# Two gated cross-attentions, an iterated expert FFN and a top-2 MoE

A Trainium2 kernel in Tile, and a series of changes to it. Each change is traced through the code, then its result is given.

The kernel handles 2048 tokens in four blocks of 512 and runs four stages in turn: multi-head cross-attention, an iterated expert update, a single-head cross-attention, and a top-2 mixture of experts. TensorE does matmuls and transposes into PSUM, ScalarE does activations and many copies out of PSUM, and VectorE and GpSimd do the elementwise work, with each attention row's maximum subtracted before its exponential. The residual stream lives in tag `x` of `resid`, six slots of 2 KiB, and `const` keeps the context, its transpose and the shared weights. The first two stages each have their own SBUF and PSUM pools, the last two share theirs, and all are closed when their stages end; SBUF has about 208 KiB usable per partition (the Trainium skill, "SBUF — State Buffer"). Order between engines comes from dependencies tracked per tile, and a slot is reused once all accesses to its former tile are done.

## The inputs

The reference program's inputs, by name, type and shape:

~~~text
x: float32 [8, 256, 128]
ctx_1024: float32 [8, 256, 128]
g_xattn: float32 [2]
g_ffn: float32 [2]
L0_xattn_Wq: float32 [128, 128]
L0_xattn_bq: float32 [128]
L0_xattn_Wk: float32 [128, 128]
L0_xattn_bk: float32 [128]
L0_xattn_Wv: float32 [128, 128]
L0_xattn_bv: float32 [128]
L0_xattn_Wo: float32 [128, 128]
L0_xattn_bo: float32 [128]
L0_ffn_integration_weight: float32 [128]
L0_ffn_mu: float32 [128]
L0_ffn_router_w1: float32 [128, 32]
L0_ffn_router_b1: float32 [32]
L0_ffn_router_w2: float32 [32, 8]
L0_ffn_router_b2: float32 [8]
L0_ffn_halt_w1: float32 [128, 32]
L0_ffn_halt_b1: float32 [32]
L0_ffn_halt_w2: float32 [32, 1]
L0_ffn_halt_b2: float32 [1]
L0_ffn_expert_w1: float32 [8, 256, 64]
L0_ffn_expert_b1: float32 [8, 64]
L0_ffn_expert_w2: float32 [8, 64, 384]
L0_ffn_expert_b2: float32 [8, 384]
L0_ffn_shared_w1: float32 [256, 64]
L0_ffn_shared_b1: float32 [64]
L0_ffn_shared_w2: float32 [64, 384]
L0_ffn_shared_b2: float32 [384]
L0_ffn_shared_weight: float32 []
L0_ffn_refine_w1: float32 [128, 256]
L0_ffn_refine_b1: float32 [256]
L0_ffn_refine_w2: float32 [256, 128]
L0_ffn_refine_b2: float32 [128]
L1_ffn_Wr: float32 [128, 8]
L1_ffn_br: float32 [8]
L1_ffn_W1: float32 [8, 128, 512]
L1_ffn_b1: float32 [8, 512]
L1_ffn_W2: float32 [8, 128, 512]
L1_ffn_b2: float32 [8, 512]
L1_ffn_W3: float32 [8, 512, 128]
L1_ffn_b3: float32 [8, 128]
~~~

## The kernel

This version passes the check below.

~~~python
import math
from contextlib import ExitStack
import concourse.bass as bass
import concourse.tile as tile
from concourse import mybir
from concourse.masks import make_identity
from concourse._compat import with_exitstack
F32 = mybir.dt.float32
BF16 = mybir.dt.bfloat16
AF = mybir.ActivationFunctionType
ALU = mybir.AluOpType
AX = mybir.AxisListType
PSUM = bass.MemoryType.PSUM
P = 128
D = 128
S = 256
NB = 8
TB = 512
NBLK = NB * S // TB
TT = TB // P
H = 16
HD = 8
HP = 32
NG = 4
E = 8
DFF = 512
FC = DFF // P
EPS = 1e-5
DT = 0.1
LOW = -3.0e38
COLS = {}
ROWS = {}
def _lay(table, *items):
    at = 0
    for name, n in items:
        table[name] = (at, at + n)
        at += n
    return at
NCOL = _lay(
    COLS, ("bq", 4), ("bk", 4), ("hid", 5), ("sb2", 3), ("mu", 1), ("rfb1", 2),
    ("b1", E * FC), ("b2", E * FC), ("b3", E),
)
NROW = _lay(
    ROWS, ("gates", 5), ("halt_b2", 1), ("router_b2", 8), ("br", 8), ("rev", 8),
    ("bv", D), ("bo", D), ("rfb2", D), ("iw", D),
)
@with_exitstack
def flamingo_kernel(ctx: ExitStack, tc: tile.TileContext, a: dict, out: bass.AP):
    nc = tc.nc
    xd = a["x"].rearrange("b s d -> (b s) d").rearrange("(n t p) d -> n p t d", p=P, t=TT)
    cd = a["ctx"].rearrange("b s d -> (b s) d").rearrange("(n t p) d -> n p t d", p=P, t=TT)
    od = out.rearrange("b s d -> (b s) d").rearrange("(n t p) d -> n p t d", p=P, t=TT)
    const = ctx.enter_context(tc.tile_pool(name="const", bufs=1))
    resid = ctx.enter_context(tc.tile_pool(name="resid", bufs=6))
    small = ctx.enter_context(tc.tile_pool(name="small", bufs=3))
    attn0 = ctx.enter_context(ExitStack())
    awp = attn0.enter_context(tc.tile_pool(name="a_w", bufs=1))
    def load(name, shape, src=None, pool=const):
        t = pool.tile(shape, F32, tag=name, name=name)
        nc.sync.dma_start(t, a[name] if src is None else src)
        return t
    xs, ctok = [], []
    for n in range(NBLK):
        xt = resid.tile([P, TT, D], F32, tag="x", name=f"x0_{n}")
        nc.sync.dma_start(xt, xd[n])
        xs.append(xt)
        ct = const.tile([P, TT, D], F32, tag=f"ctok{n}", name=f"ctok{n}")
        nc.scalar.dma_start(ct, cd[n])
        ctok.append(ct)
        if n == 0:
            wqk = load("wqk", [P, 2, NG, P], pool=awp)
            wvo = load("wvo", [P, 2, D], pool=awp)
            colt = load("cols", [P, NCOL])
            rowt = load("rows", [P, NROW], a["rows"].partition_broadcast(P))
    w1 = load("w1", [P, 2, 5, P])
    w2s = load("w2s", [P, 3 * D + E])
    ew2 = load("ew2", [P, 4, 3 * D])
    b2sel = load("b2sel", [32, 2, 3 * D])
    sel = load("sel", [32, 10, P])
    rfw1 = load("rfw1", [P, 2 * D])
    rfw2 = load("rfw2", [P, 2, D])
    def col(name, i=0, n=1):
        at = COLS[name][0] + i
        return colt[:, at : at + n]
    def row(name):
        return rowt[:, ROWS[name][0] : ROWS[name][1]]
    ident = const.tile([P, P], F32, tag="ident", name="ident")
    make_identity(nc, ident)
    neghalf = const.tile([P, TT], F32, tag="neghalf", name="neghalf")
    nc.gpsimd.memset(neghalf, -0.5)
    tg = const.tile([P, 4], F32, tag="tg", name="tg")
    nc.scalar.activation(tg, row("gates")[:, 0:4], AF.Tanh)
    swt = const.tile([P, 3], F32, tag="swt", name="swt")
    nc.scalar.activation(swt[:, 0:1], row("gates")[:, 4:5], AF.Tanh, scale=0.5)
    nc.vector.tensor_scalar(swt[:, 1:2], swt[:, 0:1], 0.5, 0.5, ALU.mult, ALU.add)
    hnsw = const.tile([P, 2], F32, tag="hnsw", name="hnsw")
    nc.vector.tensor_scalar(hnsw[:, 0:1], swt[:, 0:1], -0.25, 0.25, ALU.mult, ALU.add)
    nc.vector.tensor_scalar(hnsw[:, 1:2], swt[:, 0:1], 0.25, -0.25, ALU.mult, ALU.add)
    sb2h = const.tile([P, 3], F32, tag="sb2h", name="sb2h")
    nc.vector.tensor_scalar(sb2h, col("sb2", 0, 3), 0.5, None, ALU.mult)
    hb2h = const.tile([P, 1], F32, tag="hb2h", name="hb2h")
    nc.vector.tensor_scalar(hb2h, row("halt_b2"), 0.5, None, ALU.mult)
    csw = const.tile([P, TB], F32, tag="csw", name="csw")
    nc.gpsimd.memset(csw, 1.0)
    nc.vector.tensor_scalar(csw, csw, swt[:, 1:2], None, ALU.mult)
    def bcast(ap, n):
        return ap.unsqueeze(1).to_broadcast([ap.shape[0], n, ap.shape[1]])
    def layernorm(src, pool, tag, name):
        stats = small.tile([P, TT, 6], F32, tag="stats", name=f"st_{name}")
        mv = small.tile([P, TT, 2], F32, tag="mv", name=f"mv_{name}")
        for t in range(TT):
            nc.vector.bn_stats(stats[:, t, :], src[:, t, :])
            nc.vector.bn_aggr(mv[:, t, :], stats[:, t, :])
        rstd = small.tile([P, TT], F32, tag="rstd", name=f"rs_{name}")
        nc.gpsimd.tensor_scalar(rstd, mv[:, :, 1], EPS, None, ALU.add)
        nc.gpsimd.tensor_tensor(rstd, rstd, neghalf, ALU.pow)
        dst = pool.tile([P, TT, D], F32, tag=tag, name=f"{tag}_{name}")
        for t in range(TT):
            nc.vector.tensor_scalar(
                dst[:, t, :], src[:, t, :], mv[:, t, 0:1], rstd[:, t : t + 1],
                ALU.subtract, ALU.mult,
            )
        return dst
    def transposed(src, psp, pool, tag, name):
        ps = psp.tile([P, TB], F32, tag="ps", name=f"pt_{tag}_{name}")
        for t in range(TT):
            nc.tensor.transpose(ps[:, t * P : (t + 1) * P], src[:, t, :], ident)
        dst = pool.tile([P, TB], F32, tag=tag, name=f"{tag}_{name}")
        nc.scalar.copy(dst, ps)
        return dst
    def top2(logits, oh0, oh1, pool, name):
        shape = [P, TT, E]
        m = pool.tile([P, 4, TT], F32, tag="tk_m", name=f"tkm_{name}")
        q = pool.tile(shape, F32, tag="tk_q", name=f"tkq_{name}")
        rest = pool.tile(shape, F32, tag="tk_r", name=f"tkr_{name}")
        rev = bcast(row("rev"), TT)
        def wide(v):
            return v.unsqueeze(2).to_broadcast(shape)
        left = logits
        for k, oh in enumerate((oh0, oh1)):
            nc.vector.tensor_reduce(m[:, 2 * k, :], left, AX.X, ALU.max)
            nc.vector.tensor_tensor(q, left, wide(m[:, 2 * k, :]), ALU.is_equal)
            nc.vector.tensor_tensor(q, q, rev, ALU.mult)
            nc.vector.tensor_reduce(m[:, 2 * k + 1, :], q, AX.X, ALU.max)
            nc.vector.tensor_tensor(oh, q, wide(m[:, 2 * k + 1, :]), ALU.is_equal)
            if k == 0:
                nc.vector.tensor_scalar(rest, oh, LOW, None, ALU.mult)
                nc.vector.tensor_tensor(rest, rest, logits, ALU.add)
                left = rest
        th = pool.tile([P, TT], F32, tag="tk_t", name=f"tkt_{name}")
        nc.vector.tensor_tensor(th, m[:, 0, :], m[:, 2, :], ALU.subtract)
        nc.scalar.activation(th, th, AF.Tanh, scale=0.5)
        return th
    ctxT = []
    with tc.tile_pool(name="ps_c", bufs=2, space=PSUM) as psc:
        for n in range(NBLK):
            ctxT.append(transposed(ctok[n], psc, const, f"ctxT{n}", "c"))
    with attn0 as st:
        sb = st.enter_context(tc.tile_pool(name="a_sb", bufs=2))
        pexp = st.enter_context(tc.tile_pool(name="a_p", bufs=4))
        pss = st.enter_context(tc.tile_pool(name="a_sc", bufs=2, space=PSUM))
        psp = st.enter_context(tc.tile_pool(name="a_ps", bufs=4, space=PSUM))
        vaugs, mts = [], []
        for i in range(2):
            v = sb.tile([P, 2, H, HP], F32, tag=f"vaug{i}", name=f"vaug{i}", bufs=1)
            nc.gpsimd.memset(v, 0.0)
            nc.gpsimd.memset(v[:, :, :, HD : HD + 1], 1.0)
            vaugs.append(v)
        for i in range(4):
            m = sb.tile([P, 2, P], F32, tag=f"mt{i}", name=f"mt{i}", bufs=1)
            nc.gpsimd.memset(m, 0.0)
            mts.append(m)
        kms = []
        for i, eng in enumerate((nc.vector, nc.gpsimd)):
            m = sb.tile([P, NG, 4, TB], F32, tag=f"km{i}", name=f"km{i}", bufs=1)
            eng.memset(m, 0.0)
            kms.append(m)
        for n in range(NBLK):
            xn = layernorm(xs[n], sb, "xn", f"a{n}")
            xnT = transposed(xn, psp, sb, "xnT", f"a{n}")
            qT = sb.tile([P, NG, TB], F32, tag="qT", name=f"qT_{n}")
            km = kms[n % 2]
            for g in range(NG):
                ps = psp.tile([P, TB], F32, tag="ps", name=f"pq_{n}_{g}")
                nc.tensor.matmul(ps, wqk[:, 0, g, :], xnT, start=True, stop=True)
                nc.vector.tensor_scalar(qT[:, g, :], ps, col("bq", g), None, ALU.add)
                ps = psp.tile([P, TB], F32, tag="ps", name=f"pk_{n}_{g}")
                nc.tensor.matmul(ps, wqk[:, 1, g, :], ctxT[n], start=True, stop=True)
                for j in range(4):
                    r = slice(HP * j, HP * (j + 1))
                    nc.scalar.activation(
                        km[r, g, j, :], ps[r, :], AF.Identity, bias=col("bk", g)[r, :]
                    )
            x1 = resid.tile([P, TT, D], F32, tag="x", name=f"x1_{n}")
            xb = sb.tile([P, TT, D], F32, tag="xb", name=f"xb_{n}")
            nc.vector.scalar_tensor_tensor(
                xb, bcast(row("bo"), TT), tg[:, 0:1], xs[n], ALU.mult, ALU.add
            )
            for hb in range(2):
                b = 2 * n + hb
                o = hb * S
                vaug = vaugs[b % 2]
                for kt in range(2):
                    ps = psp.tile([P, TB], F32, tag="ps", name=f"pv_{b}_{kt}")
                    nc.tensor.matmul(
                        ps[:, :D], ctxT[n][:, o + kt * P : o + (kt + 1) * P], wvo[:, 0, :],
                        start=True, stop=True,
                    )
                    nc.vector.tensor_tensor(
                        vaug[:, kt, :, 0:HD],
                        ps[:, :D].rearrange("p (h c) -> p h c", c=HD),
                        row("bv").rearrange("p (h c) -> p h c", c=HD),
                        ALU.add,
                    )
                avs = sb.tile([P, NG, S], F32, tag="avs", name=f"avs_{b}")
                for g in range(NG):
                    mt = mts[(b * NG + g) % 4]
                    mtv = mt.rearrange("p q (j c) -> p q j c", c=HP)
                    for jp in range(2):
                        sc = pss.tile([P, 2, TB], F32, tag="sc", name=f"s1_{b}_{g}_{jp}")
                        for qt in range(2):
                            nc.tensor.matmul(
                                sc[:, qt, :].rearrange("p (j k) -> p j k", j=2),
                                qT[:, g, o + qt * P : o + (qt + 1) * P],
                                km[:, g, 2 * jp : 2 * jp + 2, o : o + S],
                                start=True, stop=True,
                            )
                        nc.vector.tensor_reduce(
                            mtv[:, :, 2 * jp : 2 * jp + 2, HD],
                            sc.rearrange("p q (j k) -> p q j k", j=2),
                            AX.X, ALU.max, negate=True,
                        )
                    ps = psp.tile([P, TB], F32, tag="ps", name=f"pm_{b}_{g}")
                    for qt in range(2):
                        nc.tensor.transpose(ps[:, qt * P : (qt + 1) * P], mt[:, qt, :], ident)
                    q2 = sb.tile([P, S], F32, tag="q2", name=f"q2_{b}_{g}", bufs=3)
                    nc.vector.tensor_tensor(q2, qT[:, g, o : o + S], ps[:, :S], ALU.add)
                    pav = psp.tile([P, TB], F32, tag="ps", name=f"pav_{b}_{g}")
                    for jp in range(2):
                        sc = pss.tile([P, 2, TB], F32, tag="sc", name=f"s2_{b}_{g}_{jp}")
                        for j2 in range(2):
                            for kt in range(2):
                                nc.tensor.matmul(
                                    sc[:, j2, kt * S : (kt + 1) * S],
                                    km[:, g, 2 * jp + j2, o + kt * P : o + (kt + 1) * P],
                                    q2,
                                    start=True, stop=True,
                                )
                        pe = pexp.tile([P, 2, TB], F32, tag="pe", name=f"pe_{b}_{g}_{jp}")
                        nc.scalar.activation(pe, sc, AF.Exp, scale=1.0 / math.sqrt(HD))
                        for j2 in range(2):
                            j = 2 * jp + j2
                            for kt in range(2):
                                nc.tensor.matmul(
                                    pav[HP * j : HP * (j + 1), :S],
                                    vaug[:, kt, NG * g + j, :],
                                    pe[:, j2, kt * S : (kt + 1) * S],
                                    start=(kt == 0), stop=(kt == 1),
                                )
                    nc.vector.tensor_copy(avs[:, g, :], pav[:, :S])
                at = sb.tile([P, 2, D], F32, tag="at", name=f"at_{b}")
                for qt in range(2):
                    ps = psp.tile([P, TB], F32, tag="ps", name=f"po_{b}_{qt}")
                    for g in range(NG):
                        nc.tensor.transpose(
                            ps[:, g * P : (g + 1) * P], avs[:, g, qt * P : (qt + 1) * P], ident
                        )
                    pv = ps.rearrange("p (h c) -> p h c", c=HP)
                    rec = small.tile([P, H], F32, tag="rec", name=f"rec_{b}_{qt}")
                    nc.vector.reciprocal(rec, pv[:, :, HD])
                    nc.vector.tensor_tensor(
                        at[:, qt, :].rearrange("p (h c) -> p h c", c=HD),
                        pv[:, :, 0:HD],
                        rec.unsqueeze(2).to_broadcast([P, H, HD]),
                        ALU.mult,
                    )
                ps = psp.tile([P, TB], F32, tag="ps", name=f"pat_{b}")
                for qt in range(2):
                    nc.tensor.transpose(ps[:, qt * P : (qt + 1) * P], at[:, qt, :], ident)
                atT = sb.tile([P, S], F32, tag="atT", name=f"atT_{b}")
                nc.scalar.copy(atT, ps[:, :S])
                py = psp.tile([P, TB], F32, tag="ps", name=f"py_{b}")
                for qt in range(2):
                    nc.tensor.matmul(
                        py[:, qt * P : (qt + 1) * P], atT[:, qt * P : (qt + 1) * P],
                        wvo[:, 1, :], start=True, stop=True,
                    )
                nc.vector.scalar_tensor_tensor(
                    x1[:, 2 * hb : 2 * hb + 2, :],
                    py[:, :S].rearrange("p (t d) -> p t d", d=D),
                    tg[:, 0:1],
                    xb[:, 2 * hb : 2 * hb + 2, :],
                    ALU.mult, ALU.add,
                )
            xs[n] = x1
    with ExitStack() as st:
        sb = st.enter_context(tc.tile_pool(name="b_sb", bufs=2))
        psp = st.enter_context(tc.tile_pool(name="b_ps", bufs=8, space=PSUM))
        def start_block(n):
            s = {"n": n}
            s["xf"] = layernorm(xs[n], sb, "xf", f"b{n}")
            s["x"] = transposed(s["xf"], psp, sb, "xT0", f"b{n}")
            s["v"] = None
            return s
        def hidden(s, it):
            n = s["n"]
            h = sb.tile([P, 5, TB], F32, tag="h", name=f"h_{n}_{it}")
            for c in (4, 0, 1, 2, 3):
                ps = psp.tile([P, TB], F32, tag="ps", name=f"ph_{n}_{it}_{c}")
                nc.tensor.matmul(ps, w1[:, 0, c, :], s["x"], start=True, stop=it == 0)
                if it:
                    nc.tensor.matmul(ps, w1[:, 1, c, :], s["v"], start=False, stop=True)
                nc.scalar.activation(h[:, c, :], ps, AF.Gelu, bias=col("hid", c))
            s["h"] = h
            ps = psp.tile([P, TB], F32, tag="ps", name=f"phalt_{n}_{it}")
            nc.tensor.matmul(ps, w2s[64:96, 0:P], h[64:96, 4, :], start=True, stop=True)
            halt = sb.tile([P, TB], F32, tag="halt", name=f"halt_{n}_{it}")
            nc.scalar.activation(halt, ps, AF.Tanh, bias=hb2h, scale=0.5)
            nc.gpsimd.tensor_scalar(halt, halt, 0.5, 0.5, ALU.mult, ALU.add)
            s["halt"] = halt
            xmn = sb.tile([P, TB], F32, tag="xmn", name=f"xmn_{n}_{it}")
            nc.vector.tensor_scalar(xmn, s["x"], -1.0, col("mu"), ALU.mult, ALU.add)
            s["xmn"] = xmn
        def route(s):
            n, h = s["n"], s["h"]
            ps = psp.tile([P, TB], F32, tag="ps", name=f"prt_{n}")
            for t in range(TT):
                nc.tensor.matmul(
                    ps[:, t * E : (t + 1) * E], h[96:128, 4, t * P : (t + 1) * P],
                    w2s[96:128, 3 * D : 3 * D + E], start=True, stop=True,
                )
            lg = sb.tile([P, TT, E], F32, tag="lg", name=f"lg_{n}")
            nc.vector.tensor_tensor(
                lg, ps[:, : TT * E].rearrange("p (t e) -> p t e", e=E),
                bcast(row("router_b2"), TT), ALU.add,
            )
            rt = sb.tile([P, TT, 32], F32, tag="rt", name=f"rt_{n}")
            nc.gpsimd.memset(rt, 0.0)
            th = top2(lg, rt[:, :, 0:E], rt[:, :, E : 2 * E], sb, f"b{n}")
            nc.vector.tensor_scalar(
                rt[:, :, 16], th, hnsw[:, 0:1], hnsw[:, 0:1], ALU.mult, ALU.add
            )
            nc.vector.tensor_scalar(
                rt[:, :, 17], th, hnsw[:, 1:2], hnsw[:, 0:1], ALU.mult, ALU.add
            )
            ps = psp.tile([P, TB], F32, tag="ps", name=f"prT_{n}")
            for t in range(TT):
                nc.tensor.transpose(ps[0:32, t * P : (t + 1) * P], rt[:, t, :], ident)
            rtT = sb.tile([32, TB], F32, tag="rtT", name=f"rtT_{n}")
            nc.scalar.copy(rtT, ps[0:32, :])
            s["rtT"] = rtT
            masks = sb.tile([P, 8, TB], BF16, tag="masks", name=f"masks_{n}")
            cw = sb.tile([P, 3, TB], F32, tag="cw", name=f"cw_{n}")
            nc.gpsimd.tensor_copy(cw[:, 0, :], csw)
            for i in range(10):
                ps = psp.tile([P, TB], F32, tag="ps", name=f"pmk_{n}_{i}")
                nc.tensor.matmul(ps, sel[:, i, :], rtT, start=True, stop=True)
                if i < 8:
                    nc.vector.tensor_copy(masks[:, i, :], ps)
                else:
                    nc.scalar.copy(cw[:, i - 7, :], ps)
            s["masks"], s["cw"] = masks, cw
        def control(s, it):
            n, h = s["n"], s["h"]
            hm0 = sb.tile([P, 4, TB], F32, tag="hm", name=f"hm_{n}_{it}")
            nc.vector.tensor_tensor(hm0, h[:, 0:4, :], s["masks"][:, 0:4, :], ALU.mult)
            nc.gpsimd.tensor_tensor(
                h[:, 0:4, :], h[:, 0:4, :], s["masks"][:, 4:8, :], ALU.mult
            )
            shape = [P, 3, TB]
            relu = sb.tile(shape, F32, tag="relu", name=f"relu_{n}_{it}")
            absb = sb.tile(shape, F32, tag="absb", name=f"absb_{n}_{it}")
            tgt = sb.tile(shape, F32, tag="tgt", name=f"tgt_{n}_{it}")
            tat = None
            if it:
                tat = sb.tile(shape, F32, tag="tat", name=f"tat_{n}_{it}")
            for i in range(3):
                for m in (0, 1, 2) if it else (1, 2):
                    mc = slice(m * D, (m + 1) * D)
                    ps = psp.tile([P, TB], F32, tag="ps", name=f"pc_{n}_{it}_{i}_{m}")
                    if i == 0:
                        nc.tensor.matmul(ps, w2s[0:64, mc], h[0:64, 4, :], start=True, stop=True)
                    else:
                        hm = hm0 if i == 1 else h
                        for c in range(4):
                            nc.tensor.matmul(
                                ps, ew2[:, c, mc], hm[:, c, :], start=(c == 0), stop=False
                            )
                        nc.tensor.matmul(
                            ps, b2sel[:, i - 1, mc], s["rtT"], start=False, stop=True
                        )
                    if m == 1:
                        bias = col("sb2", 1) if i == 0 else 0.0
                        nc.scalar.activation(absb[:, i, :], ps, AF.Abs, bias=bias)
                        nc.vector.tensor_scalar(relu[:, i, :], ps, bias, 0.0, ALU.add, ALU.max)
                    else:
                        bias = sb2h[:, m : m + 1] if i == 0 else 0.0
                        dst = tgt if m == 2 else tat
                        nc.scalar.activation(dst[:, i, :], ps, AF.Tanh, bias=bias, scale=0.5)
            s["relu"], s["absb"], s["tg"], s["ta"] = relu, absb, tgt, tat
        def softplus(s):
            nc.scalar.activation(s["absb"], s["absb"], AF.Exp, scale=-1.0)
            nc.scalar.activation(s["absb"], s["absb"], AF.Ln, bias=1.0)
            nc.gpsimd.tensor_tensor(s["relu"], s["relu"], s["absb"], ALU.add)
        def update(s, it):
            n = s["n"]
            vn, g = s["relu"], s["tg"]
            nc.vector.tensor_tensor(vn, vn, bcast(s["xmn"], 3), ALU.mult)
            if it:
                vh = sb.tile([P, TB], F32, tag="xg", name=f"vh_{n}")
                nc.gpsimd.tensor_scalar(vh, s["v"], 0.5, 0.0, ALU.mult, ALU.add)
                nc.vector.scalar_tensor_tensor(
                    s["ta"], s["ta"], 1.0, bcast(vh, 3), ALU.add, ALU.mult
                )
                nc.gpsimd.tensor_tensor(vn, vn, s["ta"], ALU.add)
            nc.vector.tensor_tensor(vn, vn, s["cw"], ALU.mult)
            nc.vector.scalar_tensor_tensor(g, g, 1.0, vn, ALU.add, ALU.mult)
            xg = sb.tile([P, TB], F32, tag="xg", name=f"xg_{n}_{it}")
            nc.gpsimd.tensor_tensor(xg, g[:, 0, :], g[:, 1, :], ALU.add)
            nc.gpsimd.tensor_tensor(xg, xg, g[:, 2, :], ALU.add)
            nc.vector.scalar_tensor_tensor(
                xg, xg, 0.5 * DT, s["halt"], ALU.mult, ALU.mult
            )
            xT = sb.tile([P, TB], F32, tag="xT", name=f"xT_{n}_{it}", bufs=3)
            nc.vector.tensor_tensor(xT, s["x"], xg, ALU.add)
            s["x"] = xT
            if it == 0:
                v = sb.tile([P, TB], F32, tag="v", name=f"v_{n}")
                nc.gpsimd.tensor_tensor(v, vn[:, 0, :], vn[:, 1, :], ALU.add)
                nc.gpsimd.tensor_tensor(v, v, vn[:, 2, :], ALU.add)
                nc.vector.tensor_tensor(v, v, s["halt"], ALU.mult)
                s["v"] = v
        def refine(s):
            n = s["n"]
            hr = sb.tile([P, 2, TB], F32, tag="hm", name=f"hr_{n}")
            for c in range(2):
                ps = psp.tile([P, TB], F32, tag="ps", name=f"phr_{n}_{c}")
                nc.tensor.matmul(ps, rfw1[:, c * P : (c + 1) * P], s["x"], start=True, stop=True)
                nc.scalar.activation(hr[:, c, :], ps, AF.Gelu, bias=col("rfb1", c))
            ps = psp.tile([P, TB], F32, tag="ps", name=f"prf_{n}")
            for t in range(TT):
                for c in range(2):
                    nc.tensor.matmul(
                        ps[:, t * P : (t + 1) * P], hr[:, c, t * P : (t + 1) * P],
                        rfw2[:, c, :], start=(c == 0), stop=(c == 1),
                    )
            y = sb.tile([P, TT, D], F32, tag="xg", name=f"y_{n}")
            nc.vector.tensor_tensor(
                y, ps.rearrange("p (t d) -> p t d", d=D), bcast(row("rfb2"), TT), ALU.add
            )
            nc.gpsimd.tensor_tensor(y, y, bcast(row("iw"), TT), ALU.mult)
            nc.gpsimd.tensor_tensor(y, y, s["xf"], ALU.add)
            x2 = resid.tile([P, TT, D], F32, tag="x", name=f"x2_{n}")
            nc.vector.scalar_tensor_tensor(x2, y, tg[:, 2:3], xs[n], ALU.mult, ALU.add)
            xs[n] = x2
        for half in range(NBLK // 2):
            blocks = [start_block(2 * half + i) for i in range(2)]
            for it in range(2):
                for s in blocks:
                    hidden(s, it)
                    if it == 0:
                        route(s)
                for s in blocks:
                    control(s, it)
                for s in blocks:
                    softplus(s)
                for s in blocks:
                    update(s, it)
            for s in blocks:
                refine(s)
    with ExitStack() as st:
        wp = st.enter_context(tc.tile_pool(name="d_w", bufs=1))
        wgt = []
        for name, shape in (
            ("W1", [P, E, DFF]), ("W2", [P, E, DFF]), ("W3", [P, E, FC, D]),
        ):
            wgt.append(wp.tile(shape, F32, tag=name, name=name))
        for e in range(E):
            nc.sync.dma_start(wgt[0][:, e, :], a["W1"][e])
            nc.sync.dma_start(wgt[1][:, e, :], a["W2"][e])
            nc.sync.dma_start(wgt[2][:, e], a["W3"][e].rearrange("(c p) d -> p c d", p=P))
        W1, W2, W3 = wgt
        wr = load("wr", [P, E], pool=wp)
        sele = load("sele", [E, E, P], pool=wp)
        sb = st.enter_context(tc.tile_pool(name="d_sb", bufs=2))
        psp = st.enter_context(tc.tile_pool(name="d_ps", bufs=8, space=PSUM))
        for n in range(NBLK):
            xn = layernorm(xs[n], sb, "xn", f"c{n}")
            xnT = transposed(xn, psp, sb, "xnT", f"c{n}")
            x3 = resid.tile([P, TT, D], F32, tag="x", name=f"x3_{n}")
            for hb in range(2):
                b = 2 * n + hb
                o = hb * S
                sc = psp.tile([P, TB], F32, tag="ps", name=f"cs_{b}")
                for qt in range(2):
                    nc.tensor.matmul(
                        sc[:, qt * S : (qt + 1) * S], xnT[:, o + qt * P : o + (qt + 1) * P],
                        ctxT[n][:, o : o + S], start=True, stop=True,
                    )
                nm = small.tile([P, 2], F32, tag="nm", name=f"nm_{b}")
                nc.vector.tensor_reduce(
                    nm, sc.rearrange("p (q k) -> p q k", q=2), AX.X, ALU.max, negate=True
                )
                pe = sb.tile([P, 2, S], F32, tag="pe", name=f"cpe_{b}")
                sm = small.tile([P, 2], F32, tag="sm", name=f"sm_{b}")
                for qt in range(2):
                    nc.scalar.activation(
                        pe[:, qt, :], sc[:, qt * S : (qt + 1) * S], AF.Exp,
                        bias=nm[:, qt : qt + 1], accum_out=sm[:, qt : qt + 1],
                    )
                ps = psp.tile([P, TB], F32, tag="ps", name=f"cpt_{b}")
                for kt in range(2):
                    for qt in range(2):
                        nc.tensor.transpose(
                            ps[:, kt * S + qt * P : kt * S + (qt + 1) * P],
                            pe[:, qt, kt * P : (kt + 1) * P], ident,
                        )
                pT = sb.tile([P, 2, S], F32, tag="pT", name=f"pT_{b}")
                nc.vector.tensor_copy(pT, ps.rearrange("p (k q) -> p k q", k=2))
                po = psp.tile([P, TB], F32, tag="ps", name=f"cpo_{b}")
                for qt in range(2):
                    for kt in range(2):
                        nc.tensor.matmul(
                            po[:, qt * P : (qt + 1) * P], pT[:, kt, qt * P : (qt + 1) * P],
                            ctok[n][:, 2 * hb + kt, :], start=(kt == 0), stop=(kt == 1),
                        )
                rs = small.tile([P, 2], F32, tag="rs", name=f"crs_{b}")
                nc.vector.reciprocal(rs, sm)
                nc.vector.tensor_scalar(rs, rs, tg[:, 1:2], None, ALU.mult)
                for qt in range(2):
                    nc.vector.scalar_tensor_tensor(
                        x3[:, 2 * hb + qt, :], po[:, qt * P : (qt + 1) * P],
                        rs[:, qt : qt + 1], xs[n][:, 2 * hb + qt, :], ALU.mult, ALU.add,
                    )
            xs[n] = x3
        for n in range(NBLK):
            xn = layernorm(xs[n], sb, "xn", f"d{n}")
            xnT = transposed(xn, psp, sb, "dxT", f"d{n}")
            ps = psp.tile([P, TB], F32, tag="ps", name=f"dr_{n}")
            for t in range(TT):
                nc.tensor.matmul(
                    ps[:, t * E : (t + 1) * E], xnT[:, t * P : (t + 1) * P], wr,
                    start=True, stop=True,
                )
            lg = sb.tile([P, TT, E], F32, tag="lg", name=f"dlg_{n}")
            nc.vector.tensor_tensor(
                lg, ps[:, : TT * E].rearrange("p (t e) -> p t e", e=E),
                bcast(row("br"), TT), ALU.add,
            )
            oh = sb.tile([P, 2, TT, E], F32, tag="oh", name=f"oh_{n}")
            th = top2(lg, oh[:, 0], oh[:, 1], sb, f"d{n}")
            ws = sb.tile([P, 2, TT], F32, tag="ws", name=f"ws_{n}")
            nc.vector.tensor_scalar(ws[:, 0, :], th, 0.5, 0.5, ALU.mult, ALU.add)
            nc.vector.tensor_scalar(ws[:, 1, :], th, -0.5, 0.5, ALU.mult, ALU.add)
            nc.vector.tensor_tensor(
                oh, oh, ws.unsqueeze(3).to_broadcast([P, 2, TT, E]), ALU.mult
            )
            cw = sb.tile([P, TT, E], F32, tag="cwt", name=f"cwt_{n}")
            nc.vector.tensor_tensor(cw, oh[:, 0], oh[:, 1], ALU.add)
            ps = psp.tile([P, TB], F32, tag="ps", name=f"dcT_{n}")
            for t in range(TT):
                nc.tensor.transpose(ps[0:E, t * P : (t + 1) * P], cw[:, t, :], ident)
            cwT = sb.tile([E, TB], F32, tag="cwT", name=f"cwT_{n}")
            nc.scalar.copy(cwT, ps[0:E, :])
            acc = sb.tile([P, TB], F32, tag="acc", name=f"acc_{n}")
            for e in range(E):
                ps = psp.tile([P, TB], F32, tag="ps", name=f"dcw_{n}_{e}")
                nc.tensor.matmul(ps, sele[:, e, :], cwT, start=True, stop=True)
                cwe = sb.tile([P, TB], F32, tag="cwe", name=f"cwe_{n}_{e}")
                nc.scalar.copy(cwe, ps)
                hg = sb.tile([P, FC, TB], F32, tag="hg", name=f"hg_{n}_{e}")
                for c in range(FC):
                    i = e * FC + c
                    fc = slice(c * P, (c + 1) * P)
                    pa = psp.tile([P, TB], F32, tag="ps", name=f"da_{n}_{i}")
                    nc.tensor.matmul(pa, W1[:, e, fc], xnT, start=True, stop=True)
                    pb = psp.tile([P, TB], F32, tag="ps", name=f"db_{n}_{i}")
                    nc.tensor.matmul(pb, W2[:, e, fc], xnT, start=True, stop=True)
                    nc.scalar.activation(hg[:, c, :], pa, AF.Silu, bias=col("b1", i))
                    nc.vector.scalar_tensor_tensor(
                        hg[:, c, :], pb, col("b2", i), hg[:, c, :], ALU.add, ALU.mult
                    )
                po = psp.tile([P, TB], F32, tag="ps", name=f"do_{n}_{e}")
                for c in range(FC):
                    nc.tensor.matmul(
                        po, W3[:, e, c, :], hg[:, c, :], start=(c == 0), stop=(c == FC - 1)
                    )
                dst = acc if e == 0 else cwe
                nc.vector.scalar_tensor_tensor(
                    dst, po, col("b3", e), cwe, ALU.add, ALU.mult
                )
                if e:
                    nc.gpsimd.tensor_tensor(acc, acc, cwe, ALU.add)
            ps = psp.tile([P, TB], F32, tag="ps", name=f"dT_{n}")
            for t in range(TT):
                nc.tensor.transpose(
                    ps[:, t * P : (t + 1) * P], acc[:, t * P : (t + 1) * P], ident
                )
            x4 = sb.tile([P, TT, D], F32, tag="x4", name=f"x4_{n}")
            nc.vector.scalar_tensor_tensor(
                x4, ps.rearrange("p (t d) -> p t d", d=D), tg[:, 3:4], xs[n],
                ALU.mult, ALU.add,
            )
            nc.sync.dma_start(od[n], x4)
def _layout(i):
    import numpy as np
    f = np.float32
    def heads(w):
        o = np.zeros((NG, 4, HP) + w.shape[1:], f)
        o[:, :, :HD] = w.reshape((NG, 4, HD) + w.shape[1:])
        return o
    def put(dst, table, name, v):
        dst[..., table[name][0] : table[name][1]] = v
    g = {k: np.asarray(v) for k, v in i.items()}
    a = {"x": g["x"], "ctx": g["ctx_1024"]}
    wqk = np.zeros((D, 2, NG, P), f)
    for k, name in enumerate(("L0_xattn_Wq", "L0_xattn_Wk")):
        wqk[:, k] = heads(g[name]).reshape(NG, P, D).transpose(2, 0, 1)
    a["wqk"] = wqk
    a["wvo"] = np.stack([g["L0_xattn_Wv"].T, g["L0_xattn_Wo"].T], 1)
    cols = np.zeros((P, NCOL), f)
    bk = heads(g["L0_xattn_bk"])
    bk[:, :, HD] = 1.0
    put(cols, COLS, "bq", heads(g["L0_xattn_bq"]).reshape(NG, P).T)
    put(cols, COLS, "bk", bk.reshape(NG, P).T)
    hid = np.concatenate([
        g["L0_ffn_expert_b1"].reshape(-1), g["L0_ffn_shared_b1"], g["L0_ffn_halt_b1"],
        g["L0_ffn_router_b1"],
    ])
    put(cols, COLS, "hid", hid.reshape(5, P).T)
    put(cols, COLS, "sb2", g["L0_ffn_shared_b2"].reshape(3, D).T)
    put(cols, COLS, "mu", g["L0_ffn_mu"][:, None])
    put(cols, COLS, "rfb1", g["L0_ffn_refine_b1"].reshape(2, D).T)
    put(cols, COLS, "b1", g["L1_ffn_b1"].reshape(E * FC, P).T)
    put(cols, COLS, "b2", g["L1_ffn_b2"].reshape(E * FC, P).T)
    put(cols, COLS, "b3", g["L1_ffn_b3"].T)
    a["cols"] = cols
    rows = np.zeros((NROW,), f)
    put(rows, ROWS, "gates", np.concatenate([
        g["g_xattn"], g["g_ffn"], g["L0_ffn_shared_weight"].reshape(1),
    ]))
    put(rows, ROWS, "halt_b2", g["L0_ffn_halt_b2"])
    put(rows, ROWS, "router_b2", g["L0_ffn_router_b2"])
    put(rows, ROWS, "br", g["L1_ffn_br"])
    put(rows, ROWS, "rev", np.arange(E, 0, -1))
    put(rows, ROWS, "bv", g["L0_xattn_bv"])
    put(rows, ROWS, "bo", g["L0_xattn_bo"])
    put(rows, ROWS, "rfb2", g["L0_ffn_refine_b2"])
    put(rows, ROWS, "iw", g["L0_ffn_integration_weight"])
    a["rows"] = rows
    w1 = np.zeros((D, 2, 5 * P), f)
    ew1 = g["L0_ffn_expert_w1"].transpose(1, 0, 2).reshape(2, D, E * 64)
    w1[:, :, : E * 64] = ew1.transpose(1, 0, 2)
    w1[:, :, 512:576] = g["L0_ffn_shared_w1"].reshape(2, D, 64).transpose(1, 0, 2)
    w1[:, 0, 576:608] = g["L0_ffn_halt_w1"]
    w1[:, 0, 608:640] = g["L0_ffn_router_w1"]
    a["w1"] = w1.reshape(D, 2, 5, P)
    w2s = np.zeros((P, 3 * D + E), f)
    w2s[0:64, : 3 * D] = g["L0_ffn_shared_w2"]
    w2s[64:96, :P] = g["L0_ffn_halt_w2"]
    w2s[96:128, 3 * D :] = g["L0_ffn_router_w2"]
    a["w2s"] = w2s
    a["ew2"] = g["L0_ffn_expert_w2"].reshape(4, P, 3 * D).transpose(1, 0, 2)
    b2sel = np.zeros((32, 2, 3 * D), f)
    sel = np.zeros((32, 10, P), f)
    for k in range(2):
        b2sel[k * E : (k + 1) * E, k] = g["L0_ffn_expert_b2"]
        for e in range(E):
            sel[k * E + e, k * 4 + e // 2, (e % 2) * 64 : (e % 2 + 1) * 64] = 1.0
        sel[16 + k, 8 + k] = 1.0
    a["b2sel"], a["sel"] = b2sel, sel
    a["rfw1"] = g["L0_ffn_refine_w1"]
    a["rfw2"] = g["L0_ffn_refine_w2"].reshape(2, P, D).transpose(1, 0, 2)
    a["wr"] = g["L1_ffn_Wr"]
    sele = np.zeros((E, E, P), f)
    sele[np.arange(E), np.arange(E)] = 1.0
    a["sele"] = sele
    for name in ("W1", "W2", "W3"):
        a[name] = g["L1_ffn_" + name]
    return {k: np.ascontiguousarray(v) for k, v in a.items()}
def kernel(**inputs):
    import concourse.bacc as _bacc
    import concourse.tile as _tile
    from concourse.bass_utils import run_bass_kernel_spmd as _run
    nc = _bacc.Bacc("TRN2", target_bir_lowering=False, num_devices=1)
    arrays, args = {}, {}
    for name, v in _layout(inputs).items():
        arrays[f"in_{name}_dram"] = v
        args[name] = nc.dram_tensor(
            f"in_{name}_dram", v.shape, mybir.dt.from_np(v.dtype), kind="ExternalInput"
        ).ap()
    o = nc.dram_tensor("out_0_dram", (NB, S, D), F32, kind="ExternalOutput").ap()
    with _tile.TileContext(nc) as tc:
        flamingo_kernel(tc, args, o)
    r = _run(nc, [arrays], core_ids=[0])
    return r.results[0]["out_0_dram"]
~~~

## The check

Each version is built for the chip and then run in the instruction-level simulator with its race detector on. The run must end, and the outputs must be finite and agree with the reference within bounds. A version can fail by a data race (a PSUM bank conflict among them), a semaphore race, a deadlock, NaN or inf, wrong values, a read of memory that it has not written, or a refusal by the build. The simulator fills memory that was never written with NaN and refuses most reads of bytes that still belong to an earlier tile. Tile gives a tile its slot at its first write; tiles of one tag take their slots in the order in which the code first writes them, while other ready work may be reordered; a deadlock over slots is found when the kernel is built.

## Change 1, to the kernel above

~~~diff
--- before.py
+++ after.py
@@ -170,27 +170,18 @@
             m = sb.tile([P, 2, P], F32, tag=f"mt{i}", name=f"mt{i}", bufs=1)
             nc.gpsimd.memset(m, 0.0)
             mts.append(m)
-        kms = []
-        for i, eng in enumerate((nc.vector, nc.gpsimd)):
-            m = sb.tile([P, NG, 4, TB], F32, tag=f"km{i}", name=f"km{i}", bufs=1)
-            eng.memset(m, 0.0)
-            kms.append(m)
         for n in range(NBLK):
             xn = layernorm(xs[n], sb, "xn", f"a{n}")
             xnT = transposed(xn, psp, sb, "xnT", f"a{n}")
-            qT = sb.tile([P, NG, TB], F32, tag="qT", name=f"qT_{n}")
-            km = kms[n % 2]
-            for g in range(NG):
-                ps = psp.tile([P, TB], F32, tag="ps", name=f"pq_{n}_{g}")
-                nc.tensor.matmul(ps, wqk[:, 0, g, :], xnT, start=True, stop=True)
-                nc.vector.tensor_scalar(qT[:, g, :], ps, col("bq", g), None, ALU.add)
-                ps = psp.tile([P, TB], F32, tag="ps", name=f"pk_{n}_{g}")
-                nc.tensor.matmul(ps, wqk[:, 1, g, :], ctxT[n], start=True, stop=True)
-                for j in range(4):
-                    r = slice(HP * j, HP * (j + 1))
-                    nc.scalar.activation(
-                        km[r, g, j, :], ps[r, :], AF.Identity, bias=col("bk", g)[r, :]
-                    )
+            qk = []
+            for i, (src, bias) in enumerate(((xnT, "bq"), (ctxT[n], "bk"))):
+                t = sb.tile([P, NG, TB], F32, tag=f"qk{i}", name=f"qk{i}_{n}")
+                for g in range(NG):
+                    ps = psp.tile([P, TB], F32, tag="ps", name=f"pqk{i}_{n}_{g}")
+                    nc.tensor.matmul(ps, wqk[:, i, g, :], src, start=True, stop=True)
+                    nc.scalar.activation(t[:, g, :], ps, AF.Identity, bias=col(bias, g))
+                qk.append(t)
+            qT, kT = qk
             x1 = resid.tile([P, TT, D], F32, tag="x", name=f"x1_{n}")
             xb = sb.tile([P, TT, D], F32, tag="xb", name=f"xb_{n}")
             nc.vector.scalar_tensor_tensor(
@@ -215,19 +206,21 @@
                 avs = sb.tile([P, NG, S], F32, tag="avs", name=f"avs_{b}")
                 for g in range(NG):
                     mt = mts[(b * NG + g) % 4]
-                    mtv = mt.rearrange("p q (j c) -> p q j c", c=HP)
+                    mtv = mt.rearrange("p q (j c) -> p j q c", c=HP)
                     for jp in range(2):
                         sc = pss.tile([P, 2, TB], F32, tag="sc", name=f"s1_{b}_{g}_{jp}")
-                        for qt in range(2):
-                            nc.tensor.matmul(
-                                sc[:, qt, :].rearrange("p (j k) -> p j k", j=2),
-                                qT[:, g, o + qt * P : o + (qt + 1) * P],
-                                km[:, g, 2 * jp : 2 * jp + 2, o : o + S],
-                                start=True, stop=True,
-                            )
+                        for j2 in range(2):
+                            r = slice(HP * (2 * jp + j2), HP * (2 * jp + j2 + 1))
+                            for qt in range(2):
+                                nc.tensor.matmul(
+                                    sc[:, j2, qt * S : (qt + 1) * S],
+                                    qT[r, g, o + qt * P : o + (qt + 1) * P],
+                                    kT[r, g, o : o + S],
+                                    start=True, stop=True,
+                                )
                         nc.vector.tensor_reduce(
-                            mtv[:, :, 2 * jp : 2 * jp + 2, HD],
-                            sc.rearrange("p q (j k) -> p q j k", j=2),
+                            mtv[:, 2 * jp : 2 * jp + 2, :, HD],
+                            sc.rearrange("p j (q k) -> p j q k", q=2),
                             AX.X, ALU.max, negate=True,
                         )
                     ps = psp.tile([P, TB], F32, tag="ps", name=f"pm_{b}_{g}")
@@ -239,11 +232,12 @@
                     for jp in range(2):
                         sc = pss.tile([P, 2, TB], F32, tag="sc", name=f"s2_{b}_{g}_{jp}")
                         for j2 in range(2):
+                            r = slice(HP * (2 * jp + j2), HP * (2 * jp + j2 + 1))
                             for kt in range(2):
                                 nc.tensor.matmul(
                                     sc[:, j2, kt * S : (kt + 1) * S],
-                                    km[:, g, 2 * jp + j2, o + kt * P : o + (kt + 1) * P],
-                                    q2,
+                                    kT[r, g, o + kt * P : o + (kt + 1) * P],
+                                    q2[r, :],
                                     start=True, stop=True,
                                 )
                         pe = pexp.tile([P, 2, TB], F32, tag="pe", name=f"pe_{b}_{g}_{jp}")
~~~

The masked `km` tiles are dropped, and both score passes instead contract 32-partition slices, of `qT` and `kT` in the first and of `kT` and `q2` in the second, with `sc` regrouped by head. Two things are to be checked: whether each PSUM bank of `sc` is written from only one 32-row slice `r` at a time, and whether `mtv[:, 2 * jp : 2 * jp + 2, :, HD]` puts each negated maximum in its own head's and query tile's column.

`sc` is `[P, 2, TB]` in F32, 4 KiB per partition, so index `j2` selects one 2 KiB bank. In both passes `r` covers 32 rows from `HP * (2 * jp + j2)`, and its matmuls write only `sc[:, j2, ...]`, two outputs of 256 columns. The Trainium skill's PSUM page forbids different row tiles in one bank at the same time; the two slices of a `jp` write two different banks. The next `jp` takes the other `pss` slot, and reuse waits for the reduction or `AF.Exp` that reads it. Those 32 rows hold all of one head's nonzero channels, so the short contraction loses nothing.

The reduction over `k` leaves head, then query tile. `mtv` from `"p q (j c) -> p j q c"` has the same order, so each value lands in `mt[p, qt, 32 * j + 8]`. After the transposes, row 32j+8 of `q2` holds head j's negated maximum, which meets the 1.0 that `bk[:, :, HD] = 1.0` puts in `kT`. `pe[:, j2, ...]` then meets `vaug[:, kt, NG * g + j, :]` for the same head.

Verdict: it passes the check.

Result: the version passed the check.

## Change 2, to the kernel above

~~~diff
--- before.py
+++ after.py
@@ -501,8 +501,8 @@
                 nc.vector.tensor_reduce(
                     nm, sc.rearrange("p (q k) -> p q k", q=2), AX.X, ALU.max, negate=True
                 )
-                pe = sb.tile([P, 2, S], F32, tag="pe", name=f"cpe_{b}")
-                sm = small.tile([P, 2], F32, tag="sm", name=f"sm_{b}")
+                pe = sb.tile([P, 2, S], F32, tag="pe", name=f"cpe_{n}_{hb}", bufs=4)
+                sm = sb.tile([P, 2], F32, tag="sm", name=f"sm_{n}_{hb}", bufs=4)
                 for qt in range(2):
                     nc.scalar.activation(
                         pe[:, qt, :], sc[:, qt * S : (qt + 1) * S], AF.Exp,
~~~

In the second attention, `pe` gets four slots, `sm` moves from `small` to `sb` with four slots, and both are named by `n` and `hb`. Two things are to be checked: whether the enlarged `d_sb` pool fits in SBUF beside `const`, `resid`, `small` and `d_w`, and whether both columns of each `sm` are written through `accum_out` before `nc.vector.reciprocal(rs, sm)` reads them.

With each tile padded to 32 bytes per partition, `const` takes 43.72 KiB, `resid` 12, and `small` without `sm` 0.84. `d_w` holds three 16 KiB weights plus `wr` and `sele`, 52.03 KiB. In `d_sb`, four 2 KiB `pe` slots take 8 KiB, four `sm` slots 0.125, and the remaining tags in two slots each 49.75, so 57.88 in all. The sum is 166.47 KiB of about 208. The earlier stages only see `small` shrink by 96 bytes.

The loop `for qt in range(2):` issues two activations, with `accum_out=sm[:, qt : qt + 1]`, so column 0 and column 1 of the `[P, 2]` tile are each written once. `nc.vector.reciprocal(rs, sm)` follows in the same iteration and reads both columns, so its tracked dependency covers both activations. A fifth `sm` needs the first one's reciprocal, and a fifth `pe` needs the first one's transposes; both stand earlier in the code and need nothing later, so the slots turn over.

Verdict: it passes the check.

Result: the version passed the check.

## Change 3, on top of change 2

~~~diff
--- before.py
+++ after.py
@@ -484,20 +484,27 @@
         sele = load("sele", [E, E, P], pool=wp)
         sb = st.enter_context(tc.tile_pool(name="d_sb", bufs=2))
         psp = st.enter_context(tc.tile_pool(name="d_ps", bufs=8, space=PSUM))
-        for n in range(NBLK):
-            xn = layernorm(xs[n], sb, "xn", f"c{n}")
-            xnT = transposed(xn, psp, sb, "xnT", f"c{n}")
-            x3 = resid.tile([P, TT, D], F32, tag="x", name=f"x3_{n}")
-            for hb in range(2):
-                b = 2 * n + hb
+        for half in range(NBLK // 2):
+            blocks = (2 * half, 2 * half + 1)
+            batches = [(n, hb) for n in blocks for hb in range(2)]
+            xnTs, x3s, scs, sms, pes, pTs = {}, {}, {}, {}, {}, {}
+            for n in blocks:
+                xn = layernorm(xs[n], sb, "xn", f"c{n}")
+                xnTs[n] = transposed(xn, psp, sb, "xnT", f"c{n}")
+                x3s[n] = resid.tile([P, TT, D], F32, tag="x", name=f"x3_{n}")
+            for n, hb in batches:
                 o = hb * S
-                sc = psp.tile([P, TB], F32, tag="ps", name=f"cs_{b}")
+                sc = psp.tile([P, TB], F32, tag="ps", name=f"cs_{n}_{hb}")
                 for qt in range(2):
                     nc.tensor.matmul(
-                        sc[:, qt * S : (qt + 1) * S], xnT[:, o + qt * P : o + (qt + 1) * P],
+                        sc[:, qt * S : (qt + 1) * S],
+                        xnTs[n][:, o + qt * P : o + (qt + 1) * P],
                         ctxT[n][:, o : o + S], start=True, stop=True,
                     )
-                nm = small.tile([P, 2], F32, tag="nm", name=f"nm_{b}")
+                scs[n, hb] = sc
+            for n, hb in batches:
+                sc = scs[n, hb]
+                nm = sb.tile([P, 2], F32, tag="nm", name=f"nm_{n}_{hb}", bufs=4)
                 nc.vector.tensor_reduce(
                     nm, sc.rearrange("p (q k) -> p q k", q=2), AX.X, ALU.max, negate=True
                 )
@@ -508,31 +515,37 @@
                         pe[:, qt, :], sc[:, qt * S : (qt + 1) * S], AF.Exp,
                         bias=nm[:, qt : qt + 1], accum_out=sm[:, qt : qt + 1],
                     )
-                ps = psp.tile([P, TB], F32, tag="ps", name=f"cpt_{b}")
+                pes[n, hb], sms[n, hb] = pe, sm
+            for n, hb in batches:
+                ps = psp.tile([P, TB], F32, tag="ps", name=f"cpt_{n}_{hb}")
                 for kt in range(2):
                     for qt in range(2):
                         nc.tensor.transpose(
                             ps[:, kt * S + qt * P : kt * S + (qt + 1) * P],
-                            pe[:, qt, kt * P : (kt + 1) * P], ident,
+                            pes[n, hb][:, qt, kt * P : (kt + 1) * P], ident,
                         )
-                pT = sb.tile([P, 2, S], F32, tag="pT", name=f"pT_{b}")
+                pT = sb.tile([P, 2, S], F32, tag="pT", name=f"pT_{n}_{hb}", bufs=4)
                 nc.vector.tensor_copy(pT, ps.rearrange("p (k q) -> p k q", k=2))
-                po = psp.tile([P, TB], F32, tag="ps", name=f"cpo_{b}")
+                pTs[n, hb] = pT
+            for n, hb in batches:
+                pT = pTs[n, hb]
+                po = psp.tile([P, TB], F32, tag="ps", name=f"cpo_{n}_{hb}")
                 for qt in range(2):
                     for kt in range(2):
                         nc.tensor.matmul(
                             po[:, qt * P : (qt + 1) * P], pT[:, kt, qt * P : (qt + 1) * P],
                             ctok[n][:, 2 * hb + kt, :], start=(kt == 0), stop=(kt == 1),
                         )
-                rs = small.tile([P, 2], F32, tag="rs", name=f"crs_{b}")
-                nc.vector.reciprocal(rs, sm)
+                rs = small.tile([P, 2], F32, tag="rs", name=f"crs_{n}_{hb}")
+                nc.vector.reciprocal(rs, sms[n, hb])
                 nc.vector.tensor_scalar(rs, rs, tg[:, 1:2], None, ALU.mult)
                 for qt in range(2):
                     nc.vector.scalar_tensor_tensor(
-                        x3[:, 2 * hb + qt, :], po[:, qt * P : (qt + 1) * P],
+                        x3s[n][:, 2 * hb + qt, :], po[:, qt * P : (qt + 1) * P],
                         rs[:, qt : qt + 1], xs[n][:, 2 * hb + qt, :], ALU.mult, ALU.add,
                     )
-            xs[n] = x3
+            for n in blocks:
+                xs[n] = x3s[n]
         for n in range(NBLK):
             xn = layernorm(xs[n], sb, "xn", f"d{n}")
             xnT = transposed(xn, psp, sb, "dxT", f"d{n}")
~~~

The second attention is regrouped into stages over two blocks, with tiles for four batches kept in dictionaries between stages. Two things are to be checked: whether the slots of `ps`, `pe`, `sm`, `pT` and `xnT` cover all tiles held across stages without a circular wait, and whether the six slots of tag `x` hold `x3s` beside every `xs[n]` still to be read.

Per half, tag `ps` is first written by two transposes, four `cs`, four `cpt` and four `cpo` tiles, over eight slots. Only the four `scs` are kept across a stage; the others drain into a copy or an update directly. The third `cpt`, the ninth tile, can take the first transpose's slot, freed by `nc.scalar.copy(dst, ps)`, and every later wait likewise points at earlier code. `pe`, `sm`, `nm` and `pT` have four slots for four batches, and `xnT` two for two blocks. The next half's tiles wait only for reads of this half. `sms[n, hb]` hands each batch its own sums. `d_sb` grows to 62 KiB, and all pools of the stage total 170.5 of about 208.

When the stage starts, the four `x2` tiles hold four `x` slots, every `x1` having been read in `refine`. `x3_0` and `x3_1` take the other two, six in all. `x3_2` waits for a slot such as that of `x2_0`, whose last read is the `scalar_tensor_tensor` finishing `x3_0`. In the second half `x2_2`, `x2_3` and four `x3` tiles again make six.

Verdict: it passes the check.

Result: the version passed the check.

## Change 4, on top of change 3

~~~diff
--- before.py
+++ after.py
@@ -536,8 +536,8 @@
                             po[:, qt * P : (qt + 1) * P], pT[:, kt, qt * P : (qt + 1) * P],
                             ctok[n][:, 2 * hb + kt, :], start=(kt == 0), stop=(kt == 1),
                         )
-                rs = small.tile([P, 2], F32, tag="rs", name=f"crs_{n}_{hb}")
-                nc.vector.reciprocal(rs, sms[n, hb])
+                rs = small.tile([P, 2], F32, tag="rs", name=f"crs_{b}")
+                nc.vector.reciprocal(rs, sm)
                 nc.vector.tensor_scalar(rs, rs, tg[:, 1:2], None, ALU.mult)
                 for qt in range(2):
                     nc.vector.scalar_tensor_tensor(
~~~

In the final stage of the second attention, the reciprocal reads `sm` instead of `sms[n, hb]`, and `rs` is named with `b` instead of `n` and `hb`. Two things are to be checked: whether `sm` at that line is the row-sum tile of the batch being normalised, and whether `b` is bound there to a value that makes a usable name for each `rs`.

`sm` is assigned only in the loop over `batches` that runs the exponentials, four times per half, and each tile is saved by `pes[n, hb], sms[n, hb] = pe, sm`. That loop has ended before the final stage's loop starts, so the Python name `sm` there means the tile of the last batch, `(2 * half + 1, 1)`. All four passes of `nc.vector.reciprocal(rs, sm)` read this one tile. Its slot is still its own and both columns are written, so the read is ordered and finite.

The numerator `po` comes from `pTs[n, hb]`, the right batch, while `rs` holds the inverse row sums of another. In each half three of four batches are scaled by foreign sums: batches 0, 1, 2 and 4, 5, 6. Only 3 and 7 are normalised correctly.

`b` was last set by `b = 2 * n + hb` in the first attention, at `n` = 3 and `hb` = 1, so it is 7 and every name reads `crs_7`. Slots follow `tag="rs"`, and each call returns a new tile, so the name does no harm. The wrong row sums reach `x3s` and the output.

Verdict: it gives wrong values.

Result: the version gave wrong values.

~~~text
output 0 (8, 256, 128): relative error 4.307e-01 (under 2e-2 is asked for); farthest at (6, 196, 66): 9.054887771606445 for 2.346285104751587
~~~

## Change 5, on top of change 1

~~~diff
--- before.py
+++ after.py
@@ -170,6 +170,11 @@
             m = sb.tile([P, 2, P], F32, tag=f"mt{i}", name=f"mt{i}", bufs=1)
             nc.gpsimd.memset(m, 0.0)
             mts.append(m)
+        kms = []
+        for i, eng in enumerate((nc.vector, nc.gpsimd)):
+            m = sb.tile([P, NG, 4, TB], F32, tag=f"km{i}", name=f"km{i}", bufs=1)
+            eng.memset(m, 0.0)
+            kms.append(m)
         for n in range(NBLK):
             xn = layernorm(xs[n], sb, "xn", f"a{n}")
             xnT = transposed(xn, psp, sb, "xnT", f"a{n}")
~~~

Two zeroed `km` tiles, listed in `kms`, are allocated again in the first attention's `sb` pool beside the `qk0` and `qk1` tiles. Two things are to be checked: whether `a_sb` with both `km` tiles fits in SBUF together with `const`, `resid`, `small`, `a_w` and `a_p`, and whether tiles that are written by a memset and never read are scheduled and released cleanly.

Padded to 32 bytes per partition, `const` takes 43.72 KiB, `resid` 12, `small` 0.94, and `a_w` 5 for `wqk` and `wvo`, together 61.66. In the version it starts from, `a_sb` holds 32 KiB of `qk0` and `qk1`, 8 of `vaug`, 4 of `mt`, 8 of `avs`, 12 of `xn`, `xnT` and `xb`, 3 of `q2`, and 4 of `at` and `atT`: 71 KiB. Each new `km` is `[P, NG, 4, TB]` in F32, 8192 elements or 32 KiB, and the tags `km0` and `km1` give each its own slot. `a_sb` becomes 135 KiB and the running sum 196.66.

Next opens `a_p`, with four slots of `pe` at `[P, 2, TB]`, 4 KiB each, so 16 KiB. About 208 KiB are usable, which leaves 11.34. The total of 212.66 KiB does not fit, and the pool `a_p` cannot be placed.

The two memsets, one on `nc.vector` and one on `nc.gpsimd`, write whole tiles that nothing reads, so they add no wait on any reader. The tags `km0` and `km1` do keep both slots reserved, and the build has no room for `a_p`.

Verdict: the build refuses it.

Result: the version was refused by the build.

~~~text
ValueError: Not enough space for pool "a_p" with 16 kb per partition, max_allocated=0 in MemoryType.SB. There was 11.1875 kb per partition left
  Pool allocated at kernel.py:160
  line 693, in kernel: flamingo_kernel(tc, args, o)
~~~

## Change 6, on top of change 1

~~~diff
--- before.py
+++ after.py
@@ -79,6 +79,8 @@
     sel = load("sel", [32, 10, P])
     rfw1 = load("rfw1", [P, 2 * D])
     rfw2 = load("rfw2", [P, 2, D])
+    wr = load("wr", [P, E])
+    sele = load("sele", [E, E, P])
     def col(name, i=0, n=1):
         at = COLS[name][0] + i
         return colt[:, at : at + n]
@@ -88,11 +90,14 @@
     make_identity(nc, ident)
     neghalf = const.tile([P, TT], F32, tag="neghalf", name="neghalf")
     nc.gpsimd.memset(neghalf, -0.5)
+    ones = const.tile([P, TB], F32, tag="ones", name="ones")
+    nc.gpsimd.memset(ones, 1.0)
     tg = const.tile([P, 4], F32, tag="tg", name="tg")
     nc.scalar.activation(tg, row("gates")[:, 0:4], AF.Tanh)
     swt = const.tile([P, 3], F32, tag="swt", name="swt")
     nc.scalar.activation(swt[:, 0:1], row("gates")[:, 4:5], AF.Tanh, scale=0.5)
     nc.vector.tensor_scalar(swt[:, 1:2], swt[:, 0:1], 0.5, 0.5, ALU.mult, ALU.add)
+    sw = swt[:, 1:2]
     hnsw = const.tile([P, 2], F32, tag="hnsw", name="hnsw")
     nc.vector.tensor_scalar(hnsw[:, 0:1], swt[:, 0:1], -0.25, 0.25, ALU.mult, ALU.add)
     nc.vector.tensor_scalar(hnsw[:, 1:2], swt[:, 0:1], 0.25, -0.25, ALU.mult, ALU.add)
~~~

Loads of `wr` and `sele` into `const`, a `ones` tile and an alias `sw` are added, while the later loads into `wp` stay. Two things are to be checked: whether the larger `const` fits in SBUF beside `resid`, `small` and the widest stage pool, `b_sb` included, and whether the routing matmuls read `wr` and `sele` tiles whose loads precede them.

`const` takes 43.72 KiB in the version it starts from, with tiles padded to 32 bytes per partition. `wr` adds 32 bytes, `sele` at `[E, E, P]` adds 4 KiB, reserved on every partition although only eight hold data, and `ones` adds 2 KiB. `const` becomes 49.75 KiB; with `resid` at 12 and `small` at 0.94, 62.69 KiB are held through every stage. The first attention adds 5, 71 and 16 for `a_w`, `a_sb` and `a_p`, which fits.

In `b_sb` the two-slot tags are `h` 10 KiB, `masks` 8, `hm` 8, `cw`, `relu`, `absb`, `tgt` and `tat` 6 each, and seven of 2 KiB: 70, so 140 in two slots. `xT` in three slots adds 6, and the routing tiles add 1.94, giving 147.94. The sum is 210.63 KiB against about 208 usable, so `b_sb` cannot be placed.

The routing matmuls would be served: `wr = load("wr", [P, E], pool=wp)` and the `sele` load beside it rebind both names ahead of the last stage's matmuls. `sw` issues no instruction. The build stops on the size of `b_sb`.

Verdict: the build refuses it.

Result: the version was refused by the build.

~~~text
ValueError: Not enough space for pool "b_sb" with 147.9375 kb per partition, max_allocated=0 in MemoryType.SB. There was 145.15625 kb per partition left
  Pool allocated at kernel.py:296
  line 693, in kernel: flamingo_kernel(tc, args, o)
~~~
